# A change to a kernel

A Trainium2 kernel in raw Bass. Each change is traced through the code before it is run; then its result is given, and at the end why.

## The inputs

From the reference program:

~~~python
kernel_name = 'mk_conv_attn_hybrid_d2_conv_nchw512_r2_e1adaa'
~~~

The reference program's inputs, by name, type and shape:

~~~text
x: float32 [4, 256, 32, 32]
L0_conv_wk: float32 [128, 256]
L0_conv_bk: float32 [128]
L0_conv_wv: float32 [128, 256]
L0_conv_bv: float32 [128]
L0_conv_wq: float32 [128, 256]
L0_conv_bq: float32 [128]
L0_conv_wwg: float32 [128, 128]
L0_conv_bn1_g: float32 [128]
L0_conv_bn1_b: float32 [128]
L0_conv_bn1_m: float32 [128]
L0_conv_bn1_v: float32 [128]
L0_conv_wout: float32 [256, 128]
L0_conv_bout: float32 [256]
L0_conv_bn2_g: float32 [256]
L0_conv_bn2_b: float32 [256]
L0_conv_bn2_m: float32 [256]
L0_conv_bn2_v: float32 [256]
L1_attn_w_qkv: float32 [256, 768]
L1_attn_w_out: float32 [256, 256]
L1_attn_b_out: float32 [256]
L1_ffn_Wr: float32 [256, 8]
L1_ffn_W1: float32 [8, 256, 1024]
L1_ffn_b1: float32 [8, 1024]
L1_ffn_W2: float32 [8, 1024, 256]
L1_ffn_b2: float32 [8, 256]
~~~

## The kernel

This version passes the check below. Parts that the changes do not touch are left out, as marked.

~~~python
from contextlib import ExitStack
import concourse.bass as bass
from concourse import mybir
F32 = mybir.dt.float32
F16 = mybir.dt.float16
I32 = mybir.dt.int32
ALU = mybir.AluOpType
ACT = mybir.ActivationFunctionType
X_AXIS = mybir.AxisListType.X
P = 128
B, C, N = 4, 256, 1024
CC = C // P
NT = N // P
HALF = 512
IC = 128
HEADS, D = 8, 32
GH = 4
GROUPS = HEADS // GH
QK_ROWS = 3 * D
E, HID = 8, 1024
HC = HID // P
TT = 256
TILES = (2 * B * N) // TT + E - 1
REGION = B * N + TT
TABLE = TILES + 1
LOADS = 26
WSCALE = 64.0
MSCALE = 64.0
WE = 8192
BIG = 3.0e38
EPS = 1e-5
LOAD_GROUP = 16 * 10
MAX_AT = [[((st >= 4), int(st < 4 or st >= 12), (st - (4 if 4 <= st < 12 else 12)) % 16 * 2 + n)
           for n in range(2)] for st in range(16)]
ROW_AT = (4, 12)
PROJECT_AT, STATS_AT, SD_AT, RSTD_AT, NORM_AT, HIGH_AT = (0, 4, 7, 8), (6, 13), 13, 14, (14, 15, 16, 17), (16, 18)
TURN_AT, LOGIT_AT, PICK_AT, GATE_AT, RANK_AT = (18, 20, 22, 23), 24, (24, 26, 28, 29), 30, 30
FIRST_USES = 32 + 1
EXTRA_USES = 16
ROW_USES = FIRST_USES + EXTRA_USES
INVERT_AT = (1, 2, 3, 5)
GROUP_USES = 2 * (32 + 1)
TAIL_USES = 4 + 4 + 2
ROW = 2 * C + 4
FREE = 1
PLACES = ("tk_made st_res1 pv_made fT_made st_v st_res0 rT_kept_v listed "
          "hs_kept st_out0 st_out1 st_out2 st_out3 f_kept qhi_kept qlo_kept vt_kept_a vt_kept_v idx_kept "
          "nrm_kept sum_kept y_kept f_out st_q0 st_q1 y_made y_out")
def max_halves(st, early):
    if early and st < 4:
        return [(4 * st + n, k) for n in range(4) for k in range(2)]
    return [(n, k) for _, _, n in MAX_AT[st] for k in range(2)]
def hybrid_block(nc, x, wk, bk, wv, bv, wq, bq, wwg, bn1_g, bn1_b, bn1_m, bn1_v, wout, bout,
                 bn2_g, bn2_b, bn2_m, bn2_v, w_qkv, w_out, b_out, wr, w1, b1, w2, b2, out):
    ctx = ExitStack()
    def sem(name):
        return ctx.enter_context(nc.semaphore(name))
    def scratch(name, shape, dt):
        return nc.dram_tensor(name, shape, dt, kind="Internal").ap()
# ... lines 60 to 67 left out
    with ctx:
        def sb(name, shape, dt):
            return ctx.enter_context(nc.sbuf_tensor(name, shape, dt))
        WB = sb("WB", [P, E, WE], F16)
        WORK = sb("WORK", [P, 17664], F32)
        PP = [ctx.enter_context(nc.psum_tensor(f"PP{i}", [P, 2 * HALF], F32)) for i in range(4)]
        identf = sb("identf", [P, P], F32)
        ident16 = sb("ident16", [P, P], F16)
        below16 = sb("below16", [P, P], F16)
        ones16 = sb("ones16", [P, P], F16)
# ... lines 78 to 91 left out
        ebase = sb("ebase", [P, E], F32)
        toki = sb("toki", [P, B * NT, 2], I32)
        tokf = sb("tokf", [P, B * NT, 2], F32)
        tok16 = sb("tok16", [P, B * NT, 2], F16)
        placef = sb("placef", [P, 2, 2], F32)
        place = sb("place", [P, 2, 2], I32)
        gate1 = sb("gate1", [P, B * NT], F32)
        gate2 = sb("gate2", [P, B * NT], F32)
        idx = sb("idx", [P, 2, NT], I32)
        cum16 = sb("cum16", [P, NT + 1, E], F16)
        pick16 = sb("pick16", [P, NT, E], F16)
        rt = sb("rt", [P, 7, NT, E], F32)
        rs = sb("rs", [P, 6, NT], F32)
        def word_view(a, n):
            return WORK[:, a:a + n]
        o = [0]
        def take(n):
            o[0] += n
            assert o[0] <= 17664
            return word_view(o[0] - n, n)
        X = take(2048).rearrange("p (c n) -> p c n", c=CC)
        QV = take(2048)
        q_sb, v_sb = QV[:, 0:N], QV[:, N:2 * N]
        kT = take(1024)
        PA = take(3072)
# ... lines 117 to 121 left out
        VT = tok
        QS = take(2048)
# ... lines 124 to 141 left out
        QP = take(4096).bitcast(F16).rearrange("p (u f h n) -> p u f h n", u=2, f=2, h=GH)
        VV = [take(1024).rearrange("p (j d) -> p j d", j=NT)]
        KP = [None, take(2048).bitcast(F16).rearrange(stacked, h=GH)]
        OS = take(2048).rearrange("p (g n) -> p g n", g=GROUPS)
# ... lines 146 to 150 left out
        ROWS = take(NT * ROW // 2)
        whole_rows = ROWS.bitcast(F16).rearrange("p (t n) -> p t n", t=NT)
        rows = whole_rows[:, :, 0:2 * C].rearrange("p t (s c) -> p t s c", s=2)
        row_place = whole_rows[:, :, 2 * C:ROW]
        LATEW = WB[:, E - 2:E, :].rearrange("p e n -> p (e n)")
        PR = WB[:, E - 1].bitcast(F32).rearrange("p (u h n) -> p u h n", u=2, h=GH)
# ... lines 157 to 159 left out
        XS = [take(ROW) for _ in range(2)]
# ... lines 161 to 168 left out
        ZERO = take(ROW)
        zero = ZERO.bitcast(F16).rearrange("p (a n) -> p a n", a=2)
        zero_place = zero[:, :, 2 * C:ROW]
        TB = take(1408)
# ... lines 173 to 183 left out
        PHASE_C = o[0]
# ... lines 185 to 190 left out
        def parity(before):
            return before % 2 if isinstance(before, int) else ROW_USES - TAIL_USES
        def shared_bank(k):
            return PP[3][:, (k % 2) * HALF:(k % 2 + 1) * HALF]
        def hidden_bank(k):
            return PP[k // 2 % 2][:, (k % 2) * HALF:(k % 2) * HALF + TT]
        def turned_bank(u):
            return PP[3][:, u * HALF:(u + 1) * HALF].bitcast(F16)
        S = {}
        def s(name):
            if name not in S:
                S[name] = sem(name)
            return S[name]
# ... lines 204 to 221 left out
        def _(sp):
# ... lines 223 to 244 left out
            def load_x(n, c):
                sp.dma_start(X[:, c], xv[bass.ds(n, 1), :, c, :].rearrange("o p n -> p (o n)"))\
                  .then_inc(s(f"ld_x{c}"), 16)
            def load_q(b, g, par):
                for r, src in enumerate((q_hi_d, q_hi_d, q_lo_d)):
                    part = src[bass.ds(b * C + g * P, P), :].rearrange("(h d) (f n) -> d h f n", d=D, f=2)
                    for f in range(2):
                        sp.dma_start(QP[r * D:(r + 1) * D, par, f], part[:, :, f, :])\
                          .then_inc(s(f"ld_g{par}"), 16)
            def load_k(b, g, par):
                for r, src in enumerate((k_hi_d, k_lo_d, k_hi_d)):
                    part = src[bass.ds(b * C + g * P, P), :].rearrange("(h d) n -> d h n", d=D)
                    sp.dma_start(KP[par][r * D:(r + 1) * D], part).then_inc(s(f"ld_g{par}"), 16)
            def load_v(b, g, par):
                sp.dma_start(VV[par], v_d[bass.ds(b * N, N), g * P:(g + 1) * P]
                             .rearrange("(j p) d -> p j d", p=P)).then_inc(s(f"ld_g{par}"), 16)
            def load_group(b, g, par):
                load_q(b, g, par)
                load_k(b, g, par)
                load_v(b, g, par)
# ... lines 265 to 301 left out
            def store_max(par, f, n):
                sp.wait_ge(s("nmr_kept"), n)
                sp.dma_start(QP[QK_ROWS:QK_ROWS + 1, par, f].rearrange("o h n -> o (h n)"),
                             nmr[:, :]).then_inc(s(f"ld_nm{par}{f}"), 16)
            def store_res1(tail, n):
                sp.wait_ge(s("ln1_kept"), n * 4)
                sp.dma_start(res1_d[bass.ds(tail * N, N), :].rearrange("(t p) c -> p t c", p=P), t1)\
                  .then_inc(s("st_res1"), 16)
            def attend(b, first):
                for g in range(GROUPS):
                    sp.wait_ge(s("pv_made"), FREE + b * 32 + g * 16)
                    if g == 0:
                        load_group(b, 1, 1)
                    else:
                        load_group((b + 1) % B, 0, 0)
                        if not first:
                            store_res1(b - 1, b)
                        sp.wait_ge(s("st_res1"), FREE + b * 16)
                        sp.sem_inc(s("t1_free"), 1)
                        sp.dma_start(t1, res0_d[bass.ds(b * N, N), :].rearrange("(t p) c -> p t c", p=P))\
                          .then_inc(s("ld_res0"), 16)
                    store_max(g, 1, b * 4 + (2 * g + 2))
                    store_max(1 - g, 0, b * 4 + (2 * g + 3))
# ... lines 325 to 351 left out
            def load_rows(t, u, n_before):
                r = sp.value_load(tile_row[0:1, t], min_val=0, max_val=E * REGION - TT)
                sp.dma_start(whole_xs[u], list_d[bass.ds(r, TT), :].rearrange("(a p) n -> p a n", p=P))\
                  .then_inc(s(f"ld_xs{u}"), 16)
# ... lines 356 to 363 left out
            def load_half(h):
                u, at = h % 4, h * HALF
                if h >= 4:
                    sp.wait_ge(s("f_kept"), FREE + h - 3)
                    sp.wait_ge(s("fT_made"), FREE + h - 3)
                for k in range(2):
                    sp.dma_start(yg[u][:, k], y_d[k * B * N + at:k * B * N + at + HALF, :]
                                 .rearrange("(t p) c -> p t c", p=P)).then_inc(s(f"ld_y{u}"), 16)
                if h >= 2:
                    load_tokens(h)
            def load_tokens(h):
                u, at = h % 4, h * HALF
                sp.dma_start(tf[u], res1_d[at:at + HALF, :].rearrange("(t p) c -> p t c", p=P))\
                  .then_inc(s(f"ld_t{u}"), 16)
# ... lines 378 to 392 left out
            def one_where(m, op, base):
                pool.affine_select(out=m[:, :], in_=m[:, :], compare_op=op, fill=1.0, base=base,
                                   pattern=[[-1, P]], channel_multiplier=1)
# ... lines 396 to 417 left out
            def load_part(i):
                dst = stage[:, i % 2, :]
                if parts[i][2] >= 2 * CC * HID:
                    dst = dst.rearrange("p (k n) -> p k n", k=4)
                pool.dma_start(dst, parts[i][1]).then_inc(s(f"ld_stage{i % 2}"), 16)
# ... lines 423 to 439 left out
            def normalise(g, f, n):
                out_at = OS[:, g, f * HALF:(f + 1) * HALF]
                pool.wait_ge(s("rin_kept"), n + 1)
                pool.tensor_tensor(out_at, out_at, rin, ALU.mult).then_inc(s("nrm_kept"), 1)
            def tail_low(n):
                for part in range(2):
                    here = slice(part * NT // 2, (part + 1) * NT // 2)
                    pool.wait_ge(s("hi_kept"), n * 2 + (part - 1))
                    pool.tensor_tensor(rows[:, here, 1, :], ln32[:, here], rows[:, here, 0, :], ALU.subtract)\
                        .then_inc(s("rows_kept"), 1)
# ... lines 450 to 465 left out
                    pool.sem_inc(s("listed"), 1)
            def attend(b, tails):
                normalise(1, 1, b * 4 - 1)
                if tails != 1:
                    scatter(b - 1, 1)
                normalise(0, 0, b * 4)
                tail_low(b)
                normalise(0, 1, b * 4 + 1)
                normalise(1, 0, b * 4 + 2)
                scatter(b, 0)
# ... lines 476 to 496 left out
            def store_output(t, u, n):
                pool.wait_ge(s("y_kept"), FREE + t + 1)
                pool.sem_inc(s("tile_on"), 1)
                for a in range(2):
                    pool.indirect_dma_start(
                        y_d[:, :], bass.IndirectOffsetOnAxis(ap=place[:, u, a:a + 1], axis=0),
                        ysb[u][:, a], None).then_inc(s(f"st_y{u}"), 16)
                pool.wait_ge(s(f"st_y{u}"), n)
                pool.sem_inc(s("y_out"), 1)
# ... lines 506 to 514 left out
            def keep_q(n):
                act.wait_ge(s("q_made"), n + 1)
                act.activation(q_sb, PP[0][:, :], ACT.Identity, bias=vec[:, BQ:BQ + 1]).then_inc(s("q_kept"), 1)
            def keep_v(n):
                act.wait_ge(s("v_made"), n + 1)
                act.activation(v_sb, PP[1][:, :], ACT.Identity, bias=vec[:, BV:BV + 1]).then_inc(s("v_kept"), 1)
            def split_weights(b, i):
                w = stage[:, i % 2, :]
                e = (b * 2 + (E - 2 + i // 4)) % E
                at = (i % 2) * HID + (0 if i % 4 < 2 else 2 * CC * HID)
                act.wait_ge(s(f"ld_stage{i % 2}"), 16 * (b * 4 + (i // 2 + 1)))
                hi = WB[:, bass.ds(e, 1), at:at + HID].rearrange("p o n -> p (o n)")
                act.activation(hi, w, ACT.Copy, scale=WSCALE)
                act.activation(w, w, ACT.Copy, scale=WSCALE).then_inc(s("split_hi"), 1)
# ... lines 529 to 573 left out
            def tail_deviations(n):
                act.wait_ge(s("stat1_kept"), n)
                act.activation(small[:, 2], small[:, 1], ACT.Sqrt).then_inc(s("sd1_kept"), 1)
            def tail_norm(part, n):
                if part == 0:
                    act.wait_ge(s("rstd_kept"), n)
                for t in range(part * NT // 4, (part + 1) * NT // 4):
                    op = act.activation(ln32[:, t], t1[:, t], ACT.Identity,
                                        bias=small[:, 4, t:t + 1], scale=small[:, 3, t:t + 1])
                op.then_inc(s("ln1_kept"), 1)
            def tail_high(part, n):
                act.wait_ge(s("ln1_kept"), n * 4 + (2 * part - 2))
                if part == 0:
                    act.wait_ge(s("listed"), n)
                here = slice(part * NT // 2, (part + 1) * NT // 2)
                act.activation(rows[:, here, 0, :], ln32[:, here], ACT.Copy).then_inc(s("hi_kept"), 1)
            def keep_sums(g, f, n):
                act.wait_ge(s("pv_made"), n * 8 + (FREE + 8))
                act.wait_ge(s("nrm_kept"), FREE + n)
                act.activation(OS[:, g, f * HALF:(f + 1) * HALF], PP[2][:, 0:HALF], ACT.Copy)
                act.activation(rin, PP[2][:, HALF:2 * HALF], ACT.Copy).then_inc(s("sum_kept"), 1)
            def tail_gate(n):
                act.wait_ge(s("pick_kept"), n)
                act.activation(rs[:, 2], rs[:, 2], ACT.Exp, scale=1.0 / WSCALE).then_inc(s("gexp_kept"), 1)
            def attend(b, first):
                for g in range(GROUPS):
                    for st in range(16):
                        if not (first and g + st == 0):
                            act.wait_ge(s("pv_made"), b * 32 + (FREE + g * 16 + st - 1))
                        for pr in range(2):
                            act.wait_ge(s("st_made"), b * 64 + (g * 32 + st * 2 + pr + 1))
                            act.activation(PR[:, st % 2, 2 * pr:2 * pr + 2], PP[pr][:, :]
                                           .rearrange("p (h n) -> p h n", h=2), ACT.Exp).then_inc(s("e_kept"), 1)
                        if st % 8 == 0 and not (first and g + st == 0):
                            keep_sums(*divmod((g * 2 + st // 8 - 1) % 4, 2), b * 4 + (g * 2 + st // 8 - 1))
                        if not first and g * 16 + st == SD_AT:
                            tail_deviations(b)
                        if not first and g * 16 + st in NORM_AT:
                            tail_norm(NORM_AT.index(g * 16 + st), b)
                        if not first and g * 16 + st in HIGH_AT:
                            tail_high(HIGH_AT.index(g * 16 + st), b)
                        if not first and g * 16 + st == GATE_AT:
                            tail_gate(b)
# ... lines 617 to 625 left out
            def gelus(t, u, at):
                e = act.value_load(tile_e[0:1, at], min_val=0, max_val=E - 1)
                for k in range(HC):
                    act.wait_ge(s("h_made"), t * HC + (k + 1))
                    act.activation(hid[u][:, k], hidden_bank(k), ACT.Gelu,
                                   bias=b1c[:, bass.ds(e, 1), k], scale=1.0 / WSCALE)\
                       .then_inc(s("h_kept"), 1)
# ... lines 633 to 644 left out
        def _(pe):
            def product(dst, pairs, sem_name=None):
                for n, (lhsT, rhs) in enumerate(pairs):
                    mm = pe.matmul(dst, lhsT, rhs, start=(n == 0), stop=(n == len(pairs) - 1))
                if sem_name:
                    mm.then_inc(s(sem_name), 1)
            pe.wait_ge(s("pool_const"), 1)
            pe.wait_ge(s("ld_w"), 16 * LOADS)
# ... lines 653 to 664 left out
            def halves(dst, w, src, sem_name):
                for h in range(2):
                    n = slice(h * HALF, (h + 1) * HALF)
                    product(dst[:, n], [(w(c), src[:, c, n]) for c in range(CC)],
                            sem_name if h else None)
            def project_x(n, first):
                for c in range(CC):
                    pe.wait_ge(s(f"ld_x{c}"), n * 16 + 16)
                    for dst, w, name in ((PP[0], wqT, "q_made"), (PP[1], wvT, "v_made")):
# ... lines 674 to 677 left out
                        if c == CC - 1:
                            mm.then_inc(s(name), 1)
                if not first:
                    pe.wait_ge(s("tk_kept_a"), n)
# ... lines 682 to 685 left out
            def tokens(b, last):
# ... lines 687 to 701 left out
                def weigh(i):
                    pe.wait_ge(s("exp_kept"), b * NT + (i + 1))
                    pe.wait_ge(s("ks_kept"), b * NT + (i + 1))
                    if i == 0:
                        pe.wait_ge(s("vt_kept_v"), FREE + b)
                    for h in range(2):
                        mm = pe.matmul(PP[3][:, h * HALF:(h + 1) * HALF], kTs[:, i % 3],
                                       prob[i % 3][:, h * HALF:(h + 1) * HALF],
                                       start=(i == 0), stop=(i == NT - 1))
                    mm.then_inc(s("av_made"), 1)
                scores(0)
                scores(1)
# ... lines 714 to 722 left out
                for c in range(CC):
                    pe.wait_ge(s("x1_kept"), b * 2 + (c + 1))
                    for t in range(NT):
                        mm = pe.transpose(PP[2 + t // 4][:, (t % 4) * C + c * P:(t % 4) * C + (c + 1) * P],
                                          X[:, c, t * P:(t + 1) * P], identf[:, :])
                        if t % 4 == 3 and c == CC - 1:
                            mm.then_inc(s("tk_made"), 1)
                    pe.drain()
                    pe.sem_inc(s("x_used"), 1)
# ... lines 732 to 735 left out
                for c in range(CC):
                    for t in range(NT):
                        pe.wait_ge(s("ln_kept"), b * NT + (t + 1)) if c == 0 else None
                        mm = pe.transpose(PP[c][:, t * P:(t + 1) * P], ln[:, t, c * P:(c + 1) * P], identf[:, :])
                    mm.then_inc(s("lnT_made"), 1)
                pe.wait_ge(s("lnT_kept_a"), b * 2 + 2)
                if not last:
                    pe.wait_ge(s("k_kept"), b + 2)
                for u in range(4):
                    for w, d in ((0, 0), (1, 0), (0, 1)):
                        if u == 0 and d:
                            pe.wait_ge(s("lnT_kept_v"), b * 2 + 2)
                        for c in range(CC):
                            for h in range(2):
                                here = slice(h * HALF, (h + 1) * HALF)
                                mm = pe.matmul(PP[(u + 2) % 4][:, here], wqkv16[:, w, c, u * P:(u + 1) * P],
                                               lnT[:, c, d, here], start=(w + d + c == 0),
                                               stop=(d == 1 and c == CC - 1))
                    mm.then_inc(s("qk_made"), 1)
                for t in range(NT):
                    if t % 4 == 0:
# ... lines 757 to 767 left out
            def next_bank(before):
                at = uses[0]
                uses[0] += 1
                if not isinstance(before, int) or before + at >= 2:
                    pe.wait_ge(s("c_kept"), before + (at - 1))
                return shared_bank(at + parity(before))
            def max_half(n, k, f, par, before):
                h, i = n // 4, n % 4
                pe.matmul(next_bank(before), QP[0:QK_ROWS, par, f, h, i * P:(i + 1) * P],
                          KP[par][0:QK_ROWS, h, k * HALF:(k + 1) * HALF],
                          start=True, stop=True).then_inc(s("c_made"), 1)
            def max_row(f, before, n):
                bank = next_bank(before)
                pe.wait_ge(s("nm_kept"), n)
                pe.transpose(bank[0:16, 0:P], mx[:, f], identf[:, :]).then_inc(s("c_made"), 1)
            def tail_project(c, before, n):
                bank = next_bank(before)
                pe.wait_ge(s("nrm_kept"), FREE + n * 4 - (1 if c < 2 else 0))
                for t in range(2):
                    tok_at = slice((2 * c + t) * P, (2 * c + t + 1) * P)
                    product(bank[:, t * C:(t + 1) * C], [(OS[:, k, tok_at], wo_sb[:, k]) for k in range(CC)],
                            "c_made" if t else None)
            def tail_turn(c, before, n):
                bank = next_bank(before).bitcast(F16)
                pe.wait_ge(s("rows_kept"), n * 2 - (1 if c < 2 else 0))
                for t in range(2):
                    for q in range(4):
                        mm = pe.transpose(bank[:, (4 * t + q) * P:(4 * t + q + 1) * P],
                                          rows[:, 2 * c + t, q // 2, (q % 2) * P:(q % 2 + 1) * P], ident16[:, :])
                mm.then_inc(s("c_made"), 1)
            def tail_logits(before):
                bank = next_bank(before)
                pe.wait_ge(s("c_kept"), before + (uses[0] - 1))
                for t in range(NT):
                    product(bank[:, t * 2 * E:(t + 1) * 2 * E],
                            [(lnr[:, t, q], wr16[:, q % 2].rearrange("p s e -> p (s e)")) for q in range(4)],
                            "c_made" if t == NT - 1 else None)
            def tail_ranks(before, n):
                bank = next_bank(before)
                pe.wait_ge(s("pick_kept"), n)
                product(bank[:, 0:NT * E], [(below16[:, :], pick16[:, :, :].rearrange("p t e -> p (t e)")),
                                            (ones16[:, :], cum16[:, 0:NT, :].rearrange("p t e -> p (t e)"))],
                        "c_made")
            def attend(b, first):
                before = FIRST_USES if first else b * (2 * GROUP_USES + TAIL_USES) + (ROW_USES - TAIL_USES)
                uses[0] = 0
                def weigh_heads(g, st):
                    par, f, j = g % 2, st // 8, st % 8
                    pe.wait_ge(s("e_kept"), b * 64 + (g * 32 + st * 2 + 2))
                    if j == 0:
                        pe.wait_ge(s("sum_kept"), b * 4 + (FREE + g * 2 + f))
                    for h in range(GH):
                        pe.matmul(PP[2][h * D:(h + 1) * D, 0:HALF], VV[par][:, j, h * D:(h + 1) * D],
                                  PR[:, st % 2, h], start=(j == 0), stop=(j == 7))
                def sum_heads(st):
                    for h in range(GH):
                        mm = pe.matmul(PP[2][h * D:(h + 1) * D, HALF:2 * HALF], onesf[:, :],
                                       PR[:, st % 2, h], start=(st % 8 == 0), stop=(st % 8 == 7))
                    mm.then_inc(s("pv_made"), 1)
                for g in range(GROUPS):
                    for st in range(16):
# ... lines 829 to 836 left out
                        def max_quarter(q):
                            few = len(halves) // 4
                            for n, k in halves[q * few:(q + 1) * few]:
                                max_half(n, k, mf, mg, before)
                        for pr in range(2):
                            if not (first and g + st == 0):
                                pe.wait_ge(s("e_kept"), b * 64 + (g * 32 + st * 2 + pr - 1))
                            for h in (2 * pr, 2 * pr + 1):
                                mm = pe.matmul(PP[pr][:, (h % 2) * HALF:(h % 2 + 1) * HALF],
                                               KP[g][0:QK_ROWS + 1, h, j * P:(j + 1) * P],
                                               QP[0:QK_ROWS + 1, g, f, h, :], start=True, stop=True)
                            mm.then_inc(s("st_made"), 1)
                            if st == 4 and pr == 0:
                                pe.wait_ge(s(f"ld_g{1 - g}"), b * LOAD_GROUP + LOAD_GROUP * (g + 1))
# ... lines 851 to 883 left out
            for lhsT, at in ((VV[1][:, 7], 0), (None, HALF)):
                for h in range(GH):
                    mm = pe.matmul(PP[2][h * D:(h + 1) * D, at:at + HALF],
                                   onesf[:, :] if lhsT is None else lhsT[:, h * D:(h + 1) * D],
                                   PR[:, 1, h], start=False, stop=True)
            mm.then_inc(s("pv_made"), 1)
            before = B * (2 * GROUP_USES + TAIL_USES) + (ROW_USES - TAIL_USES)
            uses[0] = 0
            for c in range(4):
                tail_project(c, before, B)
            for c in range(4):
                tail_turn(c, before, B)
            tail_logits(before)
            tail_ranks(before, B)
            pe.wait_ge(s("idx_kept"), FREE + B)
            product(PP[0][:, 0:E], [(ones16[:, :], cum16[:, 0, :])], "cnt_made")
            pe.wait_ge(s("table_kept"), 1)
            pe.wait_ge(s("ld_last"), 32)
            def expert(at):
                return pe.value_load(tile_e[0:1, at], min_val=0, max_val=E - 1)
            def weights(e, off, n):
                return WB[:, bass.ds(e, 1), off:off + n].rearrange("p o n -> p (o n)")
            def turn(t, u, n_load):
                pe.wait_ge(s(f"ld_xs{u}"), n_load)
                if not (isinstance(t, int) and t < 2):
                    pe.wait_ge(s("xT_kept"), t - 1)
                for q in range(4):
                    for a in range(2):
                        at = q * TT + a * P
                        mm = pe.transpose(turned_bank(u)[:, at:at + P],
                                          xs[u][:, a, q // 2, (q % 2) * P:(q % 2 + 1) * P], ident16[:, :])
                mm.then_inc(s("xT_made"), 1)
            MEET = ((0, 0), (0, 1), (1, 0))
            def first(t, u, e):
                pe.wait_ge(s("xT_kept"), t + 1)
                for k in range(HC):
                    if not (isinstance(t, int) and k < 4):
                        pe.wait_ge(s("h_kept"), t * HC + (k - 3))
                    product(hidden_bank(k),
                            [(weights(e, (w * CC + c) * HID + k * P, P), xT[u][:, d * CC + c])
                             for w, d in MEET for c in range(CC)], "h_made")
            def second(t, u, e):
                pe.wait_ge(s("hs_kept"), FREE + t * 4 + 4)
                for a in range(2):
                    product(PP[2][:, u * HALF + a * C:u * HALF + (a + 1) * C],
                            [(hs[u][:, d, k, a * P:(a + 1) * P], weights(e, 2 * CC * HID + (w * HC + k) * C, C))
                             for w, d in MEET for k in range(HC)], "y_made" if a else None)
# ... lines 931 to 947 left out
            with pe.Fori(0, 2 * B // 4) as i:
                for u in range(4):
# ... lines 950 to 952 left out
                    for c in range(CC):
                        for t in range(4):
                            mm = pe.transpose(PP[u][:, c * HALF + t * P:c * HALF + (t + 1) * P],
                                              tf[u][:, t, c * P:(c + 1) * P], identf[:, :])
                    mm.then_inc(s("fT_made"), 1)
        @block.vector
        def _(dve):
            def per_tile(a):
                return a.unsqueeze(2).broadcast_to((P, a.shape[1], E))
            def per_expert(a, n):
                return a.unsqueeze(1).broadcast_to((P, n, E))
            dve.wait_ge(s("pe_prep"), 1)
# ... lines 965 to 967 left out
            dve.tensor_copy(b1c[:, :, :], PP[0][:, 896:896 + E * HC].rearrange("p (e k) -> p e k", e=E))
            dve.tensor_copy(tokf[:, :, :], toki[:, :, :])
            dve.tensor_copy(wwgT, PP[0][:, 768:896])
            dve.drain()
            dve.tensor_copy(tok16[:, :, :], tokf[:, :, :])
            dve.tensor_scalar(bkr, identf[:, :], 0.0, vec[:, BK:BK + 1], ALU.mult, ALU.add)
            dve.tensor_scalar(vec[:, 24:25], vec[:, V1:V1 + 1], EPS, None, ALU.add)
            dve.tensor_scalar(vec[:, 25:27], vec[:, V2:V2 + 2], EPS, None, ALU.add)
            dve.tensor_scalar(wr16[:, :, 0, :], wr_raw, WSCALE, None, ALU.mult)
            dve.memset(cum16[:, 0, :], 0.0)
            dve.drain()
            dve.scalar_tensor_tensor(out=wr16[:, :, 1, :], in0=wr_raw, scalar=WSCALE, in1=wr16[:, :, 0, :],
                                     op0=ALU.mult, op1=ALU.subtract).then_inc(s("dve_prep"), 1)
            dve.wait_ge(s("act_prep"), 1)
            dve.reciprocal(vec[:, 27:30], vec[:, 24:27])
            dve.drain()
            dve.tensor_tensor(vec[:, S1:S1 + 1], vec[:, 27:28], vec[:, G1:G1 + 1], ALU.mult)
            dve.tensor_tensor(vec[:, S2:S2 + 2], vec[:, 28:30], vec[:, G2:G2 + 2], ALU.mult)
            dve.tensor_tensor(vec[:, BO:BO + 2], vec[:, BO:BO + 2], vec[:, M2:M2 + 2], ALU.subtract)
# ... lines 987 to 1001 left out
            def statistics(src, out_sem):
                for t in range(NT):
                    dve.bn_stats(bst[:, t], src[:, t])
                dve.drain()
                deviations(out_sem)
            def deviations(out_sem):
                for t in range(NT):
                    dve.bn_aggr(mv[:, t], bst[:, t])
                dve.drain()
                dve.tensor_scalar(small[:, 1], mv[:, :, 1], EPS, None, ALU.add).then_inc(s(out_sem), 1)
            def part_statistics(part):
                dve.drain()
                for t in range(part * NT // 2, (part + 1) * NT // 2):
                    dve.bn_stats(bst[:, t], t1[:, t])
                if part == 1:
                    dve.drain()
                    deviations("stat1_kept")
            def keep_k(n):
                dve.wait_ge(s("k_made"), n + 1)
                dve.tensor_tensor(kT.rearrange("p (t o) -> p t o", t=NT), PP[2][:, :]
                                  .rearrange("p (t o) -> p t o", t=NT),
                                  kb.unsqueeze(1).broadcast_to((P, NT, P)), ALU.add).then_inc(s("k_kept"), 1)
            def tokens(b, last):
                def scale_keys(i):
                    dve.wait_ge(s("exp_kept"), b * NT + (i + 1))
                    dve.reciprocal(rinv[:, i:i + 1], rsum[:, i:i + 1])
                    dve.drain()
                    if i >= 3:
                        dve.wait_ge(s("av_made"), b * NT + (i - 2))
                    dve.tensor_scalar(kTs[:, i % 3], kT[:, i * P:(i + 1) * P], rinv[:, i:i + 1], None,
                                      ALU.mult).then_inc(s("ks_kept"), 1)
                for i in range(NT):
                    dve.wait_ge(s("sc_made"), b * NT + (i + 1))
# ... lines 1035 to 1040 left out
                for h in range(2):
                    n = slice(h * HALF, (h + 1) * HALF)
                    dve.tensor_scalar(y1[:, n], PP[3][:, n], vec[:, S1:S1 + 1], vec[:, BE1:BE1 + 1],
                                      ALU.mult, ALU.add).then_inc(s("y1_kept"), 1)
                for c in range(CC):
                    dve.wait_ge(s("cv_made"), b * 2 + (c + 1))
                    dve.scalar_tensor_tensor(out=X[:, c], in0=PP[c][:, :], scalar=vec[:, S2 + c:S2 + c + 1],
                                             in1=X[:, c], op0=ALU.mult, op1=ALU.add).then_inc(s("cv_kept"), 1)
                dve.wait_ge(s("tk_made"), FREE + b * 2 + 2)
                dve.wait_ge(s("st_v"), FREE + b * 16)
# ... lines 1051 to 1060 left out
                for t in range(NT):
                    dve.tensor_scalar(ln[:, t], tok[:, t], mv[:, t, 0:1], small[:, 3, t:t + 1],
                                      ALU.subtract, ALU.mult).then_inc(s("ln_kept"), 1)
                if not last:
                    keep_k(b + 1)
# ... lines 1066 to 1072 left out
                for u in range(4):
                    dve.wait_ge(s("qhi_kept"), FREE + b * 4 + (u + 1))
                    dve.scalar_tensor_tensor(out=qs[:, u % 2, 1], in0=PP[(u + 2) % 4][:, :],
                                             scalar=(C ** -0.5 if u < 2 else 1.0) / WSCALE, in1=qs[:, u % 2, 0],
                                             op0=ALU.mult, op1=ALU.subtract).then_inc(s("qlo_kept"), 1)
                dve.wait_ge(s("vt_made"), b * 2 + 2)
                dve.wait_ge(s("st_res0"), FREE + b * 16 + 16)
# ... lines 1080 to 1086 left out
            uses = [0]
            def bank_made(before):
                at = uses[0]
                uses[0] += 1
                dve.wait_ge(s("c_made"), before + (at + 1))
                return shared_bank(at + parity(before))
            def reduce_half(n, k, before):
                dve.tensor_reduce(mxp[:, n, k:k + 1], bank_made(before), X_AXIS, ALU.max)\
                   .then_inc(s("c_kept"), 1)
            def join_halves(f):
                dve.drain()
                dve.tensor_reduce(mx[:, f], mxp[:, :, :], X_AXIS, ALU.max, negate=True)
                dve.drain()
                dve.tensor_scalar(mx[:, f], mx[:, f], 1.0 / MSCALE, None, ALU.mult).then_inc(s("nm_kept"), 1)
            def keep_row(before, moved, n):
                bank = bank_made(before)
                if moved:
                    dve.wait_ge(s(moved), n)
                dve.tensor_copy(nmr[:, :], bank[0:16, 0:P]).then_inc(s("c_kept"), 1)
                dve.drain()
                dve.sem_inc(s("nmr_kept"), 1)
            logit, oh1, oh2, val, rest, rk, tmp = [rt[:, i] for i in range(7)]
            def tail_project(c, before, n):
                bank = bank_made(before)
                if c == 0:
                    dve.wait_ge(s("ld_res0"), n * 16)
                dve.tensor_tensor(t1[:, 2 * c:2 * c + 2], bank.rearrange("p (t c) -> p t c", t=2),
                                  t1[:, 2 * c:2 * c + 2], ALU.add).then_inc(s("c_kept"), 1)
            def tail_rstd(n):
                dve.wait_ge(s("sd1_kept"), n)
                dve.reciprocal(small[:, 3], small[:, 2])
                dve.drain()
                dve.scalar_tensor_tensor(out=small[:, 4], in0=mv[:, :, 0], scalar=-1.0, in1=small[:, 3],
                                         op0=ALU.mult, op1=ALU.mult).then_inc(s("rstd_kept"), 1)
            def tail_turn(c, before):
                dve.tensor_copy(lnr[:, 2 * c:2 * c + 2], bank_made(before).bitcast(F16)
                                .rearrange("p (t s n) -> p t s n", t=2, s=4)).then_inc(s("c_kept"), 1)
            def tail_logits(before):
                bank = bank_made(before)[:, 0:NT * 2 * E].rearrange("p (t s e) -> p t s e", t=NT, s=2)
                dve.tensor_copy(tmp, bank[:, :, 1])
                dve.drain()
                dve.tensor_tensor(logit, bank[:, :, 0], tmp, ALU.add).then_inc(s("c_kept"), 1)
            def largest(src, top):
                dve.drain()
                dve.tensor_reduce(top, src, X_AXIS, ALU.max)
                dve.drain()
                dve.tensor_tensor(val, src, per_tile(top), ALU.is_equal)
                dve.drain()
                dve.tensor_tensor(val, val, per_expert(w8[:, :], NT), ALU.mult)
            def mark(one_hot):
                dve.drain()
                dve.tensor_reduce(rs[:, 3], val, X_AXIS, ALU.max)
                dve.drain()
                dve.tensor_tensor(one_hot, per_expert(w8[:, :], NT), per_tile(rs[:, 3]), ALU.is_equal)
                dve.drain()
            def tail_pick(part):
                if part == 0:
                    largest(logit, rs[:, 0])
                elif part == 1:
                    mark(oh1)
                    dve.scalar_tensor_tensor(out=rest, in0=oh1, scalar=-BIG, in1=logit, op0=ALU.mult, op1=ALU.add)
                elif part == 2:
                    largest(rest, rs[:, 1])
                else:
                    mark(oh2)
                    dve.tensor_tensor(rs[:, 2], rs[:, 1], rs[:, 0], ALU.subtract)
                    dve.tensor_tensor(pick16[:, :, :], oh1, oh2, ALU.add)
                    dve.drain()
                    for t in range(NT):
                        dve.tensor_tensor(cum16[:, t + 1], cum16[:, t], pick16[:, t], ALU.add)
                        dve.drain()
                    dve.sem_inc(s("pick_kept"), 1)
            def tail_places(before, tail, n):
                here = bass.ds(tail * NT, NT)
                dve.wait_ge(s("gexp_kept"), n)
                dve.tensor_scalar(rs[:, 3], rs[:, 2], 1.0, None, ALU.add)
                dve.drain()
                dve.reciprocal(rs[:, 4], rs[:, 3])
                dve.drain()
                dve.tensor_copy(gate1[:, here], rs[:, 4])
                dve.tensor_tensor(gate2[:, here], rs[:, 4], rs[:, 2], ALU.mult)
                bank = bank_made(before)
                dve.tensor_copy(rk, bank[:, 0:NT * E].rearrange("p (t e) -> p t e", e=E)).then_inc(s("c_kept"), 1)
                dve.tensor_copy(cum16[:, 0], cum16[:, NT])
                dve.drain()
                dve.tensor_tensor(val, rk, per_expert(ebase[:, :], NT), ALU.add)
                dve.drain()
                dve.tensor_tensor(tmp, val, oh1, ALU.mult)
                dve.tensor_tensor(rest, val, oh2, ALU.mult)
                dve.drain()
                dve.tensor_reduce(rs[:, 0], tmp, X_AXIS, ALU.add)
                dve.tensor_reduce(rs[:, 1], rest, X_AXIS, ALU.add)
                dve.drain()
                dve.wait_ge(s("listed"), n)
                dve.tensor_copy(row_place[:, :, 0:2], tok16[:, here, :])
                dve.tensor_copy(idx[:, :, :], rs[:, 0:2]).then_inc(s("idx_kept"), 1)
                dve.drain()
            def invert_sums(part, n):
                if part == 0:
                    dve.wait_ge(s("sum_kept"), FREE + (n + 1))
                here = slice(part * P, (part + 1) * P)
                op = dve.reciprocal(rin[:, here], rin[:, here])
                if part == 3:
                    op.then_inc(s("rin_kept"), 1)
            def attend(b, first):
                before = FIRST_USES if first else b * (2 * GROUP_USES + TAIL_USES) + (ROW_USES - TAIL_USES)
                uses[0] = 0
                for g in range(GROUPS):
                    for st in range(16):
                        f, j = st // 8, st % 8
                        halves = max_halves(st, first and g == 0)
                        few = len(halves) // 4
                        for n, k in halves[:2 * few]:
                            reduce_half(n, k, before)
                        if j in INVERT_AT and (not first or g * 2 + f > 0):
                            invert_sums(INVERT_AT.index(j), b * 4 + (g * 2 + f - 1))
                        for n, k in halves[2 * few:3 * few]:
                            reduce_half(n, k, before)
                        if st in ROW_AT:
                            keep_row(before, f"ld_nm{g}{f}", b * 16 + 16)
                        for n, k in halves[3 * few:]:
                            reduce_half(n, k, before)
                        if j == 3:
                            join_halves(1 - f)
                        at = g * 16 + st
                        if not first:
                            if at in PROJECT_AT:
                                tail_project(PROJECT_AT.index(at), before, b)
                            if at in STATS_AT:
                                part_statistics(STATS_AT.index(at))
                            if at == RSTD_AT:
                                tail_rstd(b)
                            if at in TURN_AT:
                                tail_turn(TURN_AT.index(at), before)
                            if at == LOGIT_AT:
                                tail_logits(before)
                            if at in PICK_AT:
                                tail_pick(PICK_AT.index(at))
                            if at == RANK_AT:
                                tail_places(before, b - 1, b)
            for n in range(32):
                reduce_half(n // 2, n % 2, 0)
            join_halves(0)
            keep_row(0, None, 0)
            attend(0, True)
            with dve.Fori(1, B) as b:
                attend(b, False)
            for part in range(4):
                invert_sums(part, 4 * B - 1)
            before = B * (2 * GROUP_USES + TAIL_USES) + (ROW_USES - TAIL_USES)
            uses[0] = 0
            for c in range(4):
                tail_project(c, before, B)
            part_statistics(0)
            part_statistics(1)
            tail_rstd(B)
            dve.drain()
            for t in range(NT):
                op = dve.tensor_scalar(ln32[:, t], t1[:, t], mv[:, t, 0:1], small[:, 3, t:t + 1],
                                       ALU.subtract, ALU.mult)
                if t % 2:
                    op.then_inc(s("ln1_kept"), 1)
            for part in range(2):
                here = slice(part * NT // 2, (part + 1) * NT // 2)
                dve.wait_ge(s("hi_kept"), B * 2 + (part - 1))
                dve.tensor_tensor(rows[:, here, 1, :], ln32[:, here], rows[:, here, 0, :], ALU.subtract)\
                   .then_inc(s("rows_kept"), 1)
            for c in range(4):
                tail_turn(c, before)
            tail_logits(before)
            for part in range(4):
                tail_pick(part)
            tail_places(before, B - 1, B)
            dve.wait_ge(s("idx_kept"), FREE + B)
            dve.sem_inc(s("phase_b"), 1)
            dve.wait_ge(s("zero_kept"), 1)
            dve.wait_ge(s("cnt_made"), 1)
            dve.wait_ge(s("ld_b2"), 16)
            dve.tensor_copy(cnt, PP[0][:, 0:E])
            dve.tensor_copy(seqc, seq.bitcast(I32))
            dve.drain()
            over = cmp[:, 0:B * N // TT]
            dve.tensor_tensor(over, per_expert(cnt, B * N // TT), per_tile(thr), ALU.is_gt)
# ... lines 1270 to 1299 left out
            def keep_turned(t, u):
                dve.wait_ge(s("xT_made"), t + 1)
                dve.tensor_copy(xT[u].rearrange("p s n -> p (s n)"), turned_bank(u)).then_inc(s("xT_kept"), 1)
            def split_hidden(t, u):
                for j in range(HC // 2):
                    dve.wait_ge(s("h_kept"), t * HC + (2 * j + 2))
                    k = slice(2 * j, 2 * j + 2)
                    dve.tensor_copy(hs[u][:, 0, k], hid[u][:, k])
                    dve.drain()
                    dve.tensor_tensor(hs[u][:, 1, k], hid[u][:, k], hs[u][:, 0, k], ALU.subtract)\
                       .then_inc(s("hs_kept"), 1)
            def keep_places(u):
                dve.tensor_reduce(placef[:, u], xs_place[u], X_AXIS, ALU.add)\
                   .then_inc(s("places_kept"), 1)
            def keep_output(t, u, e):
                dve.wait_ge(s("y_made"), FREE + t + 1)
                dve.wait_ge(s("y_out"), FREE + t)
                dve.tensor_copy(place[:, u], placef[:, u])
                dve.drain()
                dve.scalar_tensor_tensor(
                    out=ysb[u], in0=PP[2][:, u * HALF:(u + 1) * HALF].rearrange("p (a c) -> p a c", a=2),
                    scalar=1.0 / WSCALE, in1=b2b[:, bass.ds(e, 1), :].broadcast_to((P, 2, C)),
                    op0=ALU.mult, op1=ALU.add).then_inc(s("y_kept"), 1)
            def expert(at):
                return dve.value_load(tile_e[0:1, at], min_val=0, max_val=E - 1)
# ... lines 1325 to 1362 left out
_INS = ["x", "L0_conv_wk", "L0_conv_bk", "L0_conv_wv", "L0_conv_bv", "L0_conv_wq", "L0_conv_bq",
# ... lines 1364 to 1367 left out
_OUTS = [((4, 256, 32, 32), "float32")]
def kernel(**inputs):
# ... lines 1370 to 1375 left out
    for name in _INS:
        a = _np.ascontiguousarray(inputs[name])
        arrays[f"in_{name}_dram"] = a
        args.append(nc.dram_tensor(f"in_{name}_dram", a.shape, _mybir.dt.from_np(a.dtype), kind="ExternalInput").ap())
    for i, (shape, dtype) in enumerate(_OUTS):
        dt = _mybir.dt.from_np(_np.dtype(dtype))
        args.append(nc.dram_tensor(f"out_{i}_dram", shape, dt, kind="ExternalOutput").ap())
# ... lines 1383 to 1386 left out
~~~

## The check

Each version is built for the chip and then run in the instruction-level simulator with its race detector on. The run must end, and the outputs must be finite and agree with the reference within bounds. A version can fail by a data race, a semaphore race, a deadlock, NaN or inf, wrong values, a read of memory that it has not written, or a refusal by the build. The simulator fills memory that was never written with NaN and refuses most reads of bytes that still belong to an earlier tile.

## Change 1, to the kernel above

~~~diff
--- before.py
+++ after.py
@@ -33,8 +33,9 @@
 MAX_AT = [[((st >= 4), int(st < 4 or st >= 12), (st - (4 if 4 <= st < 12 else 12)) % 16 * 2 + n)
            for n in range(2)] for st in range(16)]
 ROW_AT = (4, 12)
-PROJECT_AT, STATS_AT, SD_AT, RSTD_AT, NORM_AT, HIGH_AT = (0, 4, 7, 8), (6, 13), 13, 14, (14, 15, 16, 17), (16, 18)
-TURN_AT, LOGIT_AT, PICK_AT, GATE_AT, RANK_AT = (18, 20, 22, 23), 24, (24, 26, 28, 29), 30, 30
+PROJECT_AT, STATS_AT, VAR_AT, SD_AT, RSTD_AT = (0, 4, 6, 7), (8, 12), 14, 14, 15
+NORM_AT, HIGH_AT, TURN_AT = (15, 16, 17, 18), (17, 19), (18, 20, 21, 22)
+LOGIT_AT, PICK_AT, RANK_AT, GATE_AT = 23, (24, 26, 28, 29), 30, 31
 FIRST_USES = 32 + 1
 EXTRA_USES = 16
 ROW_USES = FIRST_USES + EXTRA_USES
@@ -98,7 +99,8 @@
         gate1 = sb("gate1", [P, B * NT], F32)
         gate2 = sb("gate2", [P, B * NT], F32)
         idx = sb("idx", [P, 2, NT], I32)
-        cum16 = sb("cum16", [P, NT + 1, E], F16)
+        held16 = sb("held16", [P, E], F16)
+        chosen = sb("chosen", [P, E], F32)[:, :]
         pick16 = sb("pick16", [P, NT, E], F16)
         rt = sb("rt", [P, 7, NT, E], F32)
         rs = sb("rs", [P, 6, NT], F32)
@@ -805,9 +807,15 @@
             def tail_ranks(before, n):
                 bank = next_bank(before)
                 pe.wait_ge(s("pick_kept"), n)
-                product(bank[:, 0:NT * E], [(below16[:, :], pick16[:, :, :].rearrange("p t e -> p (t e)")),
-                                            (ones16[:, :], cum16[:, 0:NT, :].rearrange("p t e -> p (t e)"))],
-                        "c_made")
+                pe.matmul(bank[:, 0:NT * E], below16[:, :], pick16[:, :, :].rearrange("p t e -> p (t e)"),
+                          start=True, stop=False)
+                for far in range(1, NT):
+                    pe.matmul(bank[:, far * E:NT * E], ones16[:, :],
+                              pick16[:, 0:NT - far, :].rearrange("p t e -> p (t e)"), start=False, stop=False)
+                for t in range(NT):
+                    mm = pe.matmul(bank[:, t * E:(t + 1) * E], ones16[:, :], held16[:, :],
+                                   start=False, stop=(t == NT - 1))
+                mm.then_inc(s("c_made"), 1)
             def attend(b, first):
                 before = FIRST_USES if first else b * (2 * GROUP_USES + TAIL_USES) + (ROW_USES - TAIL_USES)
                 uses[0] = 0
@@ -896,7 +904,7 @@
             tail_logits(before)
             tail_ranks(before, B)
             pe.wait_ge(s("idx_kept"), FREE + B)
-            product(PP[0][:, 0:E], [(ones16[:, :], cum16[:, 0, :])], "cnt_made")
+            product(PP[0][:, 0:E], [(ones16[:, :], held16[:, :])], "cnt_made")
             pe.wait_ge(s("table_kept"), 1)
             pe.wait_ge(s("ld_last"), 32)
             def expert(at):
@@ -974,7 +982,7 @@
             dve.tensor_scalar(vec[:, 24:25], vec[:, V1:V1 + 1], EPS, None, ALU.add)
             dve.tensor_scalar(vec[:, 25:27], vec[:, V2:V2 + 2], EPS, None, ALU.add)
             dve.tensor_scalar(wr16[:, :, 0, :], wr_raw, WSCALE, None, ALU.mult)
-            dve.memset(cum16[:, 0, :], 0.0)
+            dve.memset(held16[:, :], 0.0)
             dve.drain()
             dve.scalar_tensor_tensor(out=wr16[:, :, 1, :], in0=wr_raw, scalar=WSCALE, in1=wr16[:, :, 0, :],
                                      op0=ALU.mult, op1=ALU.subtract).then_inc(s("dve_prep"), 1)
@@ -1013,9 +1021,6 @@
                 dve.drain()
                 for t in range(part * NT // 2, (part + 1) * NT // 2):
                     dve.bn_stats(bst[:, t], t1[:, t])
-                if part == 1:
-                    dve.drain()
-                    deviations("stat1_kept")
             def keep_k(n):
                 dve.wait_ge(s("k_made"), n + 1)
                 dve.tensor_tensor(kT.rearrange("p (t o) -> p t o", t=NT), PP[2][:, :]
@@ -1152,11 +1157,25 @@
                     dve.tensor_tensor(rs[:, 2], rs[:, 1], rs[:, 0], ALU.subtract)
                     dve.tensor_tensor(pick16[:, :, :], oh1, oh2, ALU.add)
                     dve.drain()
-                    for t in range(NT):
-                        dve.tensor_tensor(cum16[:, t + 1], cum16[:, t], pick16[:, t], ALU.add)
-                        dve.drain()
                     dve.sem_inc(s("pick_kept"), 1)
             def tail_places(before, tail, n):
+                bank = bank_made(before)
+                dve.tensor_copy(rk, bank[:, 0:NT * E].rearrange("p (t e) -> p t e", e=E)).then_inc(s("c_kept"), 1)
+                dve.tensor_reduce(chosen, pick16[:, :, :].rearrange("p t e -> p e t"), X_AXIS, ALU.add)
+                dve.drain()
+                dve.tensor_tensor(val, rk, per_expert(ebase[:, :], NT), ALU.add)
+                dve.tensor_tensor(held16[:, :], held16[:, :], chosen, ALU.add)
+                dve.drain()
+                dve.tensor_tensor(tmp, val, oh1, ALU.mult)
+                dve.tensor_tensor(rest, val, oh2, ALU.mult)
+                dve.drain()
+                dve.tensor_reduce(rs[:, 0], tmp, X_AXIS, ALU.add)
+                dve.tensor_reduce(rs[:, 1], rest, X_AXIS, ALU.add)
+                dve.drain()
+                dve.wait_ge(s("listed"), n)
+                dve.tensor_copy(row_place[:, :, 0:2], tok16[:, bass.ds(tail * NT, NT), :])
+                dve.tensor_copy(idx[:, :, :], rs[:, 0:2]).then_inc(s("idx_kept"), 1)
+            def tail_gates(tail, n):
                 here = bass.ds(tail * NT, NT)
                 dve.wait_ge(s("gexp_kept"), n)
                 dve.tensor_scalar(rs[:, 3], rs[:, 2], 1.0, None, ALU.add)
@@ -1165,21 +1184,6 @@
                 dve.drain()
                 dve.tensor_copy(gate1[:, here], rs[:, 4])
                 dve.tensor_tensor(gate2[:, here], rs[:, 4], rs[:, 2], ALU.mult)
-                bank = bank_made(before)
-                dve.tensor_copy(rk, bank[:, 0:NT * E].rearrange("p (t e) -> p t e", e=E)).then_inc(s("c_kept"), 1)
-                dve.tensor_copy(cum16[:, 0], cum16[:, NT])
-                dve.drain()
-                dve.tensor_tensor(val, rk, per_expert(ebase[:, :], NT), ALU.add)
-                dve.drain()
-                dve.tensor_tensor(tmp, val, oh1, ALU.mult)
-                dve.tensor_tensor(rest, val, oh2, ALU.mult)
-                dve.drain()
-                dve.tensor_reduce(rs[:, 0], tmp, X_AXIS, ALU.add)
-                dve.tensor_reduce(rs[:, 1], rest, X_AXIS, ALU.add)
-                dve.drain()
-                dve.wait_ge(s("listed"), n)
-                dve.tensor_copy(row_place[:, :, 0:2], tok16[:, here, :])
-                dve.tensor_copy(idx[:, :, :], rs[:, 0:2]).then_inc(s("idx_kept"), 1)
                 dve.drain()
             def invert_sums(part, n):
                 if part == 0:
@@ -1214,6 +1218,9 @@
                                 tail_project(PROJECT_AT.index(at), before, b)
                             if at in STATS_AT:
                                 part_statistics(STATS_AT.index(at))
+                            if at == VAR_AT:
+                                dve.drain()
+                                deviations("stat1_kept")
                             if at == RSTD_AT:
                                 tail_rstd(b)
                             if at in TURN_AT:
@@ -1224,6 +1231,8 @@
                                 tail_pick(PICK_AT.index(at))
                             if at == RANK_AT:
                                 tail_places(before, b - 1, b)
+                            if at == GATE_AT:
+                                tail_gates(b - 1, b)
             for n in range(32):
                 reduce_half(n // 2, n % 2, 0)
             join_halves(0)
@@ -1239,6 +1248,8 @@
                 tail_project(c, before, B)
             part_statistics(0)
             part_statistics(1)
+            dve.drain()
+            deviations("stat1_kept")
             tail_rstd(B)
             dve.drain()
             for t in range(NT):
@@ -1257,6 +1268,7 @@
             for part in range(4):
                 tail_pick(part)
             tail_places(before, B - 1, B)
+            tail_gates(B - 1, B)
             dve.wait_ge(s("idx_kept"), FREE + B)
             dve.sem_inc(s("phase_b"), 1)
             dve.wait_ge(s("zero_kept"), 1)
~~~

### Trace

1. The hunks, in order.
   - Constants: PROJECT (0,4,6,7), STATS (8,12), new VAR 14, SD 14, RSTD 15, NORM 15–18, HIGH (17,19), TURN (18,20,21,22), LOGIT 23, GATE 31. PICK and RANK are unchanged.
   - Buffers: `cum16` [P,9,8] F16 goes; `held16` [P,8] F16 and `chosen` [P,8] F32 come.
   - PE `tail_ranks`: 1 + 7 + 8 matmuls into columns 0:64 of one shared bank of PP[3], reading `pick16` and `held16`.
   - PE count: `held16` replaces `cum16[:, 0, :]`.
   - DVE memset: now `held16`.
   - `part_statistics` loses its deviations.
   - `tail_pick(3)` loses the running sum. `tail_places` is rewritten and `tail_gates` split off.
   - `attend` gains the VAR and GATE calls; the end code gains deviations and `tail_gates`.

2. Constants and space. Five names meet five values, three meet three, four meet four. Space goes from 144 to 16 + 32 bytes per partition, a shrink. `chosen` is an AP through `[:, :]`, so using it bare as an operand is legal.

3. Do the new matmuls give the same ranks? The first covers 64 columns with `start=True`, so the bank's bits are cleared and the bits of columns 0:64 are set. For far=1 the output is columns 8:64 and the source `pick16[:, 0:7]`, 56 each. For far=4 it is 32:64 and 4×8. For far=7 it is 56:64 and 8. Column block t thus receives `pick16[t-far]` for far=1..t, the sum of all earlier blocks. The last eight matmuls add `held16` to each block. That equals the old `cum16[:, t]`. Every later write meets set bits and adds.

4. Does the missing stop on blocks 0–6 matter? Only the last matmul has `stop`. The Trainium skill's PSUM page states that last_mm behaves as 0x0, with no effect on the hardware. The read waits for `c_made` on the last matmul, and the TensorE page states that matmuls complete in program order. The values are therefore whole. Whether the simulator asks for a closing flag per column is not stated.

5. Who writes `held16` and `chosen` before they are read? `dve.memset(held16[:, :], 0.0)` runs in preparation, before the drain and `dve_prep`. The first PE read is behind `pick_kept` ≥ 1, incremented much later on DVE. `chosen` is written by the reduce, then a drain, then the add reads it. The reduce is over `p e t`, eight values to an F32 output, so accumulation is not in low precision. `held16` holds at most 32 per partition (one pick per token for an expert, 4·8 blocks), exact in F16.

6. Can DVE overwrite `held16` while PE reads it? `tail_places` opens with `bank_made(before)`, which waits for `c_made` of this rank use; that increment is on PE's last matmul, so all its reads are over. `pick16` is rewritten a batch later at step 29, behind the same wait. The final count on PE waits `idx_kept` ≥ FREE + B; the idx copy follows the `held16` add and two drains. Closed by those drains.

7. DVE read-after-write inside `tail_places`. `rk` copy, reduce, drain, then `val` reads `rk` and the add reads `chosen`. Drain, then `tmp` and `rest` read `val`. Drain, then the reduces. Drain, then idx reads rs[:, 0:2]. No link lacks a drain. The old final drain is gone: after idx come step 31's `reduce_half` calls into `mxp`, then `tail_gates`, which writes rs[:, 3]. Neither touches idx, `row_place` or rs[:, 0:2].

8. Does ACT's in-place exp of rs[:, 2] collide now that `tail_places` no longer waits `gexp_kept`? `tail_places` touches rs[:, 0] and rs[:, 1] only, different bytes. `tail_gates` waits `gexp_kept` ≥ n before reading rs[:, 2]. The next rewrite of rs[:, 2] is a batch later and after that wait. The gates' own chain has drains around rs[:, 3] and rs[:, 4], and the closing drain precedes `phase_b`. The lines that use gate1 and gate2 in the last phase are left out.

9. Does GATE at 31 hang? DVE finishes all halves of step 31, then waits for ACT. ACT at step 31 does its exps first, then waits `pick_kept` ≥ b, given by DVE at step 29. The exps need PE's `st_made`, which can need at most halves DVE has already reduced. No cycle. After the loop, ACT's tail is partly left out; the old order already forced `tail_gate` ahead of any wait on idx.

10. Statistics. Part 0 at step 8 reads t1 blocks 0–3, written by projections 0 and 1 at steps 0 and 4. Part 1 at 12 reads blocks 4–7, written at 6 and 7. `part_statistics` drains first. VAR at 14 drains, then aggregates all eight. ACT waits `stat1_kept` ≥ b at its step 14, after its exps of that step. RSTD at 15 waits `sd1_kept`; ACT's norm part 0 at 15 waits `rstd_kept`, again after the exps. Each wait goes to work that needs no later step. The end code has the same drain and deviations before `tail_rstd`.

11. Projection at step 6 instead of 7. PE waits `nrm_kept` ≥ FREE + 4b, from Pool's `normalise(1, 1, b*4 - 1)`, which waits `rin_kept` ≥ 4b. DVE gives it with invert part 3 at j=5, step 5, before step 6. Pool has this as the first item of its attend. It can stall, but cannot cycle. The OS columns 512:1024 that projections 2 and 3 read are rewritten only by ACT at step 16 and later, so moving the reads earlier widens the gap.

12. Norm, high, turn. ACT step 17: norm part 2, then high part 0 with `ln1_kept` ≥ 4b−2, met by parts 0 and 1 at 15 and 16. Step 19: high part 1 needs 4b, met at 18. Pool's `tail_low` follows at hi_kept 2b−1 and 2b. PE turns 0 and 1 at 18 and 20 need `rows_kept` 2b−1; turns 2 and 3 at 21 and 22 need 2b, from ACT's step 19. ACT at step 24 waits for `nrm_kept` of normalise(0,1), behind `tail_low` on Pool and DVE's step 21; both come earlier.

13. SP. `store_res1` waits `ln1_kept` ≥ 4b, now at step 18 instead of 17, so t1 is reloaded only after ACT has read it. SP next needs `nmr_kept` 4b+4, from DVE's row at step 20, whose own wait is for `ld_nm10`, issued in the g=0 part. No cycle.

14. Bank order. DVE takes halves, rows, then tails. At most one bank-using tail falls in each step, and steps 4 and 20, where a row and a tail meet, did so before. PE's calls of the tails are left out; they are presumed to go by the same constants. Total uses per batch stay the same, so `TAIL_USES` holds. `tail_logits` at 23 waits for `c_kept` of all prior uses, so `lnr` from step 22 is complete. `tail_pick(0)` at 24 starts with a drain after `logit` was written.

15. Weighing. No fault was followed to a failure. The riskiest new access is DVE's write of `held16` beside PE's reads of it, closed by `bank = bank_made(before)` at the head of `tail_places`. What remains open is the unlisted use of the constants on PE, and the simulator's view of the single stop flag. The forecast is a pass.

Verdict before the run: it passes the check (chance of passing: 86 in 100).

### Result

The version passed the check.

## Why change 1 passed

A near version failed with a data race:

~~~text
RaceCondition: Single-core race (core 0)
WRITE(held16) without proper synchronization with prior op READ(held16) which is PE instruction #3261, but this WRITE is only synchronized with PE instructions through #3260.
Prior Instruction I-5173 :  PE Matmult wait:S[idx_kept]>=5 out=[dt.float32@PP0_set:[[1024, 128], [1, 8]]] in=[dt.float16@held16_set:[[8, 128], [1, 8]], dt.float16@ones16_set:[[128, 128], [1, 128]]] start_tensor_calc=True stop_tensor_calc=True tile_size=(128, 128) tile_position=(0, 0)  update:S[cnt_made]++1
[cut]
~~~

From that version to this one:

~~~diff
--- before.py
+++ after.py
@@ -1162,6 +1162,8 @@
                 bank = bank_made(before)
                 dve.tensor_copy(rk, bank[:, 0:NT * E].rearrange("p (t e) -> p t e", e=E)).then_inc(s("c_kept"), 1)
+                dve.tensor_reduce(chosen, pick16[:, :, :].rearrange("p t e -> p e t"), X_AXIS, ALU.add)
                 dve.drain()
                 dve.tensor_tensor(val, rk, per_expert(ebase[:, :], NT), ALU.add)
+                dve.tensor_tensor(held16[:, :], held16[:, :], chosen, ALU.add)
                 dve.drain()
                 dve.tensor_tensor(tmp, val, oh1, ALU.mult)
@@ -1174,7 +1176,4 @@
                 dve.tensor_copy(row_place[:, :, 0:2], tok16[:, bass.ds(tail * NT, NT), :])
                 dve.tensor_copy(idx[:, :, :], rs[:, 0:2]).then_inc(s("idx_kept"), 1)
-                dve.tensor_reduce(chosen, pick16[:, :, :].rearrange("p t e -> p e t"), X_AXIS, ALU.add)
-                dve.drain()
-                dve.tensor_tensor(held16[:, :], held16[:, :], chosen, ALU.add)
             def tail_gates(tail, n):
                 here = bass.ds(tail * NT, NT)
~~~

The easiest place to break is the last read of `held16`. PE's `product(PP[0][:, 0:E], [(ones16[:, :], held16[:, :])], "cnt_made")` waits only for `pe.wait_ge(s("idx_kept"), FREE + B)`. In this version DVE issues `dve.tensor_tensor(held16[:, :], held16[:, :], chosen, ALU.add)` before the idx copy that carries `.then_inc(s("idx_kept"), 1)`, with three drains between them. The increment therefore implies that the final total is written.

In the near version the same reduce, drain and add stood after that copy. The message shows the PE Matmult with `wait:S[idx_kept]>=5` reading `held16`, and a later WRITE of `held16` synchronized with PE only through #3260, not #3261. The increment that admits PE came first, and nothing orders the write against the read. #3260 is likely the last rank matmul, seen through `c_made`.

The rank matmuls' own reads are safe in both orders, because `tail_places` begins with `bank_made(before)`. The kernel before the change copied `cum16[:, NT]` into `cum16[:, 0]` before the idx copy, with drains between, and so had the same protection.

The rule comes from the code and the message: a semaphore increment does not cover the reads or writes that its engine issues after it.

On a chip. No chip run of this version is shown, and a pass in the simulator leaves that open.

The trace in hindsight. The forecast was right. Step 6 decided it: it names the final count's wait on `idx_kept` and the place of the idx copy after the `held16` add, which is exactly what the near version broke. One number there is false: "the `held16` add and two drains". Three drains stand between the add and the idx copy: after the add, after `rest`, and after the two reduces. Step 15 names only `bank_made` as the closing line, which covers the rank reads; the count read is closed by step 6's line. The pass settles step 4's doubt about the single stop flag for the simulator only. Step 14 rested on the left-out PE calls of the tails, and steps 8 and 9 touched left-out lines as well. Step 14 also misstates an order: in `attend` DVE calls `keep_row` before `for n, k in halves[3 * few:]`, so a row comes before the last quarter of the halves. Step 11's "only by ACT" leaves out Pool, whose `normalise(0, 1, b * 4 + 1)` rewrites part of the same OS columns after ACT's step 16. Neither slip changes the forecast.

To carry over. When a running total is updated in a block that ends by incrementing a semaphore, check that the update is issued before the compute instruction that carries that increment (or is drained before it, where the increment is a bare `sem_inc`) for every reader that waits on it, including a single read after the loop.
